# A change to a kernel

A Trainium2 kernel in raw Bass. Each change is traced through the code before it is run; then its result is given, and at the end why.

## The inputs

From the reference program:

~~~python
kernel_name = 'mk_lm_tower_d2_tok_ids768_r4_55d991'
~~~

The reference program's inputs, by name, type and shape:

~~~text
x: int32 [32, 128]
mask_BS_i1_0: int32 [32, 128]
L0_tok_tok_w: float32 [30522, 192]
L0_tok_pos_w: float32 [128, 192]
L0_tok_type_w: float32 [2, 192]
L0_tok_gamma: float32 [192]
L0_tok_beta: float32 [192]
L0_attn_Wq: float32 [192, 192]
L0_attn_Wk: float32 [192, 192]
L0_attn_Wv: float32 [192, 192]
L0_ffn_phi: float32 [64, 16, 192]
L0_ffn_ln_g: float32 [64, 192]
L0_ffn_ln_b: float32 [64, 192]
L0_ffn_w1: float32 [64, 192, 384]
L0_ffn_b1: float32 [64, 384]
L0_ffn_w2: float32 [64, 384, 192]
L0_ffn_b2: float32 [64, 192]
L1_attn_w_qkv: float32 [576, 192]
L1_attn_w_proj: float32 [192, 192]
L1_attn_b_proj: float32 [192]
L1_ffn_router_w: float32 [192, 8]
L1_ffn_w1: float32 [8, 192, 768]
L1_ffn_b1: float32 [8, 768]
L1_ffn_w2: float32 [8, 768, 192]
L1_ffn_b2: float32 [8, 192]
~~~

## The kernel

This version passes the check below. Parts that the changes do not touch are left out, as marked.

~~~python
from contextlib import ExitStack
import concourse.bass as bass
from concourse import mybir
import numpy as np
F32 = mybir.dt.float32
F32R = mybir.dt.float32r
I32 = mybir.dt.int32
ALU = mybir.AluOpType
ACT = mybir.ActivationFunctionType
AX_X = mybir.AxisListType.X
ds = bass.ds
P = 128
NB = 32
D = 192
DR = D - P
GB = 4
# ... lines 17 to 19 left out
NS = NE0 * SP_E
NC = NS // P
# ... lines 22 to 24 left out
NE1 = 8
H1 = 768
CAP = P * NB // NE1
# ... lines 28 to 35 left out
        last = pe.matmul(out, w, m, start=n == 0, stop=n == len(pairs) - 1, **kw)
    return last
def keep_busy(pe, T, out, n):
    for _ in range(n):
        pe.matmul(out, T["spare"][:, 0:P], T["spare"][:], start=True, stop=True)
# ... lines 41 to 43 left out
class Steps:
    def __init__(self, eng, sem, turn=0, per_turn=0, start=0):
        self.eng, self.sem, self.base, self.n, self.per_turn = eng, sem, turn * per_turn + start, 0, per_turn
    def did(self, ins):
        ins.then_inc(self.sem, 1)
        self.n += 1
        return ins
    def wait(self):
        self.eng.wait_ge(self.sem, self.base + self.n)
    def wait_apart(self):
        wait_apart(self.eng, self.sem, self.base + self.n)
    def link(self, ins):
        self.did(ins)
        self.wait()
    def mark(self, ins):
        self.did(ins)
# ... lines 60 to 73 left out
def tower_program(nc, ins, out):
    with ExitStack() as ctx:
        al = Alloc(nc, ctx)
        T = {}
# ... lines 78 to 82 left out
        T["bank"] = ctx.enter_context(nc.psum_tensor("bank", [P, 8, 512], F32))
        T["xs"] = nc.dram_tensor("slot_sums", [NS, NB, 1 + D], F32, kind="Internal").ap()
        T["lg"] = nc.dram_tensor("slot_logits", [NB, P, NC, P], F32, kind="Internal").ap()
# ... lines 86 to 88 left out
        T["xm"] = nc.dram_tensor("routed_inputs", [NE1 * CAP, TAG + D], F32, kind="Internal").ap()
# ... lines 90 to 93 left out
        with ExitStack() as c1:
# ... lines 95 to 110 left out
            with ExitStack() as c3:
# ... lines 112 to 115 left out
                with ExitStack() as c4:
                    large = ExpertLoads(Alloc(nc, c4), al, "e1", NE1, H1, T["xm"], ins["w1_1"], ins["b1_1"],
# ... lines 118 to 122 left out
class ExpertLoads:
    def __init__(self, sb_of, sem_of, name, n_exp, hid, rows, w1, b1T, w2, ln=None):
# ... lines 125 to 134 left out
        if ln is not None:
            self.sums = [sb(f"slot_sums{u}", [P, 4, 1 + D]) for u in range(2)]
# ... lines 137 to 150 left out
        else:
            self.slots = [sb(f"slot_outputs_then_w1_part{k}", [P, NC * (D + 1)]) for k in range(2)]
# ... lines 153 to 178 left out
    def first_stats(self, dve, u):
        wait_apart(dve, self.rows_in[u], 16)
        st = Steps(dve, self.ln_steps, u, 9)
        s = self.sums[u][:, :, 0]
        for j in range(4):
            st.did(dve.bn_stats(self.st6[:, j, :], self.sums[u][:, j, 1:]))
        st.did(dve.scalar_tensor_tensor(self.eps_s2[u][:], s, EPS, s, ALU.mult, ALU.mult))
        st.wait_apart()
        for j in range(4):
            st.did(dve.bn_aggr(self.mv[u][:, j, :], self.st6[:, j, :]))
        st.wait()
# ... lines 190 to 193 left out
    def first_norm(self, dve, u):
        dve.wait_ge(self.rstd_ready, u + 1)
        for j in range(4):
            last = dve.tensor_scalar(self.rows[u][:, j, 0:D], self.sums[u][:, j, 1:], self.mv[u][:, j, 0:1],
                                     self.rs[u][:, j:j + 1], ALU.subtract, ALU.mult)
# ... lines 199 to 220 left out
    def first_split(self, dve, minus_upper):
        dve.wait_ge(self.x_hi_ready, 1)
        dve.tensor_tensor(self.xlo[0][:], self.xf[:, 0, :], self.xhi[0][:, 0, :].bitcast(F32), ALU.subtract)
        dve.scalar_tensor_tensor(self.xst[0][:], self.xhi[0][:, 1, :].bitcast(F32), minus_upper[:, 0:1],
                                 self.xf[:, 1, :], ALU.mult, ALU.add).then_inc(self.x_split, 1)
        dve.wait_ge(self.w1_hi_ready, 1)
        dve.tensor_tensor(self.w1lo[0][:], self.w1raw[0][:], self.w1hi[0][:].bitcast(F32), ALU.subtract
# ... lines 228 to 233 left out
class CombineLoads:
    def __init__(self, sb_of, sem_of, T, ins):
        sb, sem = sb_of.sb, sem_of.sem
        self.T, self.ins = T, ins
        self.lg = [sb(f"slot_logits{u}", [P, NC, P]) for u in range(2)]
# ... lines 239 to 242 left out
        self.rank, self.numbers = sb("rank", [P, NE1]), sb("token_numbers", [P, NB])
        self.cT = sb("combineT", [P, NC, P])
        self.W_in, self.tables_in, self.router_in = sem("qkv_weights_in"), sem("attn1_tables_in"), sem("router_in")
        self.lg_in = [sem(f"slot_logits_in{u}") for u in range(2)]
        self.W_hi_ready, self.W_split = sem("W_hi_ready"), sem("W_split")
        self.C_ready, self.C_exp = sem("C_ready"), sem("C_exp")
# ... lines 249 to 252 left out
    def sync(self, sp):
# ... lines 254 to 256 left out
        for u in range(3):
            sp.wait_ge(self.T["kept_stored"][u], 16 * ((NG * NC // 2 + 2 - u) // 3))
# ... lines 259 to 264 left out
        sp.dma_start(self.rank[:], ins["rank"].partition_broadcast(P)).then_inc(self.router_in, 16)
        sp.dma_start(self.numbers[:], ins["numbers"]).then_inc(self.router_in, 16)
    def scalar(self, act):
# ... lines 268 to 270 left out
        act.activation(self.cT[:], self.lg[0][:], ACT.Exp).then_inc(self.C_exp, 1)
    def vector(self, dve):
        dve.wait_ge(self.lg_in[0], 32)
        dve.tensor_tensor(self.lg[0][:], self.lg[0][:], self.nmb[0][:].unsqueeze(1).broadcast_to([P, NC, P]), ALU.add
                          ).then_inc(self.C_ready, 1)
        dve.wait_ge(self.W_hi_ready, 1)
        dve.tensor_tensor(self.Wlo[:], self.Wraw[:], self.Whi[:].bitcast(F32), ALU.subtract).then_inc(self.W_split, 1)
def tower_phase(nc, ins, T, small):
    with ExitStack() as ctx:
        al = Alloc(nc, ctx)
        sb, sem = al.sb, lambda n: al.sem(f"tower_{n}")
        bank, ident, h, half = T["bank"], T["ident"], T["h"], T["half"]
# ... lines 283 to 309 left out
        nmx, ssum, rinv = sb("neg_max", [P, GB]), sb("exp_sum", [P, GB]), sb("inv_sum", [P, GB])
# ... lines 311 to 344 left out
        def run_maxes(n):
            return n // NC * (NC - 1) + n % NC
        def kept_columns(n):
            return kept[:, n // 2 % 3, :, n % 2, :]
        def each_slot(slot):
            def group(g):
                return g if 0 <= g < NG else None
            def column(n):
                return n if 0 <= n < NG * NC else None
            for t in range(NG + 4):
                for s in range(NC if t < NG + 3 else 2):
                    n = (t - 3) * NC + s + 3
                    slot(t, s, group(t), group(t - 1), group(t - 2), column(n), column(n - 1), column(n - 2),
                         group(t - 4))
        with nc.Block() as block:
            @block.sync
            def _(sp):
# ... lines 362 to 376 left out
                for r in range(NE1 * CAP // (4 * P)):
                    sp.dma_start(xm[r], zero).then_inc(T["xm_filled"], 16)
                small.load_first_weights(sp)
                def slot(t, s, e, a, x, n0, n1, n2, f):
                    if n0 is not None and n0 % 2:
                        g, c = divmod(n0 - 1, NC)
# ... lines 383 to 385 left out
                    if n2 is not None:
                        g, c = divmod(n2, NC)
# ... lines 388 to 390 left out
                    if t == LAST and s == 2:
                        for g in range(NG - 3, NG):
                            sp.wait_ge(stored[g * NC % 3], 16 * (g * NC // 3 + 1))
# ... lines 394 to 444 left out
            def _(dve):
                st = Steps(dve, vector_steps)
                def norm_stats(g, st6, mv, ve, ready):
                    for j in range(GB):
                        st.did(dve.bn_stats(st6[:, j, :], hrow(g, j)))
                    st.wait_apart()
                    for j in range(GB):
                        st.did(dve.bn_aggr(mv[:, j, :], st6[:, j, :]))
                    st.wait()
                    dve.tensor_scalar(ve[:], mv[:, :, 1], EPS, None, ALU.add).then_inc(ready, 1)
                def add_types(e):
                    for j in range(GB):
                        st.did(dve.scalar_tensor_tensor(typed[:, j, :], T["dtype"][:],
                                                        T["maskf"][:, e * GB + j:e * GB + j + 1], T["pos0"][:],
                                                        ALU.mult, ALU.add))
                    st.wait()
                    dve.wait_ge(gathered[e], 16 * GB)
                    st.did(dve.tensor_tensor(h[:, e * GB:(e + 1) * GB, :], h[:, e * GB:(e + 1) * GB, :], typed[:],
                                             ALU.add))
                def embed(e, s):
# ... lines 465 to 469 left out
                    if s == 1:
                        for j in range(GB):
                            st.did(dve.scalar_tensor_tensor(hrow(e, j), hrow(e, j), mv[:, j, 0:1], T["gamma"][:],
                                                            ALU.subtract, ALU.mult))
                        if e == 0:
                            dve.wait_ge(M_hi_ready, 1)
                            dve.tensor_tensor(Mlo[:], T["M"][:], Mhi[:].bitcast(F32), ALU.subtract
                                              ).then_inc(M_split, 1)
                    if s == 2:
                        dve.wait_ge(erstd, 2 * e + 1)
                        st.wait()
                        for j in range(GB):
                            st.did(dve.scalar_tensor_tensor(hrow(e, j), hrow(e, j), rs[:, j:j + 1], T["beta"][:],
                                                            ALU.mult, ALU.add))
                    if s == 3:
                        st.wait_apart()
                        norm_stats(e, st6, mv, ve, evar)
                        if e == 0:
                            dve.wait_ge(Wv_hi_ready, 1)
                            dve.tensor_tensor(Wvlo[:], T["Wv"][:], Wvhi[:].bitcast(F32), ALU.subtract
                                              ).then_inc(Wv_split, 1)
                    if s == 4:
                        dve.wait_ge(erstd, 2 * e + 2)
                        past(dve, xT_done, 2 * e)
                        for j in range(GB):
                            last = dve.tensor_scalar(xn[:, j, 0:D], hrow(e, j), mv[:, j, 0:1], rs[:, j:j + 1],
                                                     ALU.subtract, ALU.mult)
# ... lines 497 to 500 left out
                def attn(a, s):
                    if s == 0:
                        dve.wait_ge(xT_hi_ready, a + 1)
                        past(dve, v_done, 2 * a)
                        dve.tensor_tensor(xTlo[:], xT[:, 0, :], xThi[:, 0, :].bitcast(F32), ALU.subtract)
                        dve.scalar_tensor_tensor(xTboth[:], xThi[:, 1, :].bitcast(F32), T["minus_upper"][:, 0:1],
                                                 xT[:, 1, :], ALU.mult, ALU.add).then_inc(xT_split, 1)
                    if s == 3:
# ... lines 509 to 512 left out
                        dve.tensor_reduce(nmx[:], sm[:], AX_X, ALU.max, negate=True).then_inc(score_max, 1)
                    if s == 7:
                        dve.wait_ge(exp_done, a + 1)
                        st.link(dve.reciprocal(rinv[:], ssum[:]))
                        for k, b in ((0, b4), (1, b7)):
                            dve.wait_ge(av_done, 2 * a + k + 1)
                            for j in range(2):
                                r = hrow(a, 2 * k + j)
                                last = dve.scalar_tensor_tensor(r, pair(b)[:, j, :], rinv[:, 2 * k + j:2 * k + j + 1],
                                                                r, ALU.mult, ALU.add)
                            last.then_inc(h_ready, 1)
                def slot_input(x, s):
# ... lines 525 to 527 left out
                    if s == 1:
                        dve.wait_ge(xrstd, x + 1)
                        past(dve, sums_done, NC * (x - 2))
                        xx = x3[x % 3]
                        for j in range(GB):
                            last = dve.tensor_scalar(xx[:, j, 1:1 + D], hrow(x, j), xmv[:, j, 0:1], xrs[:, j:j + 1],
                                                     ALU.subtract, ALU.mult)
                        st.link(last)
                        dve.tensor_copy(xx[:, :, 1 + D:], xx[:, :, 1 + P:1 + D]).then_inc(x3_ready, 1)
                    if s == 3:
                        dve.wait_ge(x_hi_took, 2 * x + 1)
                        dve.tensor_tensor(T["x_lo"][x % 2][:], b5, T["x_hi"][x % 2][:].bitcast(F32),
                                          ALU.subtract).then_inc(x_lo_ready, 1)
                    if s == 4:
                        dve.wait_ge(x_hi_took, 2 * x + 2)
                        dve.scalar_tensor_tensor(T["x_hi_over_lo"][x % 2][:], xhi1[:].bitcast(F32),
                                                 T["minus_upper"][:, 0:1], b5, ALU.mult, ALU.add).then_inc(x_split, 1)
                def running_max(n):
                    d, c = divmod(n, NC)
# ... lines 547 to 550 left out
                    if c == 1:
                        past(dve, mT_done, d - 1)
                        so_far = kept_columns(n - 1)
                    else:
                        dve.wait_ge(run_max_ready, run_maxes(n - 1))
                        so_far = group4(rm)
                    dve.tensor_tensor(group4(rm), so_far, kept_columns(n), ALU.max).then_inc(run_max_ready, 1)
                def phi_squared(k):
                    st.link(dve.tensor_tensor(phi_sq, T[f"phiT{k}"][:], T[f"phiT{k}"][:], ALU.mult))
                    norm = T["phi_norm"][:, k, :]
                    st.link(dve.tensor_reduce(norm, phi_sq.rearrange("d (n p) -> d p n", p=SP_E), AX_X, ALU.add))
                    dve.tensor_scalar(norm, norm, EPS_PHI, None, ALU.add).then_inc(phi_squares, 1)
                def phi_normed(k):
                    dve.wait_ge(phi_powed, k + 1)
                    phi = T[f"phiT{k}"][:].rearrange("d (n p) -> d n p", p=SP_E)
                    dve.tensor_tensor(phi, phi, T["phi_norm"][:, k:k + 1, :].broadcast_to([P, NE0, SP_E]),
                                      ALU.mult).then_inc(phi_scaled, 1)
                def phi_lo(k):
                    dve.wait_ge(phi_hi_ready, k + 1)
                    dve.tensor_tensor(T[f"phi_lo{k}"][:], T[f"phiT{k}"][:], T[f"phi_hi{k}"][:].bitcast(F32),
                                      ALU.subtract).then_inc(phi_ready, 1)
                def slot(t, s, e, a, x, n0, n1, n2, f):
                    if n0 is not None:
                        dve.wait_ge(logits, n0 + 1)
                        past(dve, exped, n0 - 1)
                        dve.tensor_reduce(nmc[:, n0 % 2, :], group4(logits_bank(n0)), AX_X, ALU.max,
# ... lines 577 to 579 left out
                    if s == 1 and f is not None:
                        dve.wait_ge(mT_done, f + 1)
                        dve.tensor_reduce(T["nm"][:, f * GB:(f + 1) * GB], group4(b5), AX_X, ALU.max,
# ... lines 583 to 625 left out
                dve.memset(zero[:, :, 1:2], float(NB * P)).then_inc(zeroed, 1)
                dve.wait_ge(tables_in, 6 * 16)
                st.did(dve.tensor_tensor(T["pos0"][:], T["pos0"][:], type0[:], ALU.add))
                st.did(dve.tensor_tensor(T["dtype"][:], type1[:], type0[:], ALU.subtract))
# ... lines 630 to 633 left out
            def _(act):
# ... lines 635 to 653 left out
                def evict(e_before, e, a, x, s):
# ... lines 655 to 666 left out
                    if s == 3 and x is not None:
                        past(act, logits, NC * (x - 1))
# ... lines 669 to 687 left out
                def keep_logits(n):
                    if n == 2:
                        act.wait_ge(T["xm_filled"], 16 * NE1 * CAP // (4 * P))
# ... lines 691 to 702 left out
                def slot(t, s, e, a, x, n0, n1, n2, f):
# ... lines 704 to 711 left out
                    if s == 3 and a is not None:
                        act.wait_ge(score_max, a + 1)
                        past(act, pT_done, a)
                        for j in range(GB):
                            last = act.activation(ex[:, j, :], sm[:, j, :], ACT.Exp, bias=nmx[:, j:j + 1],
# ... lines 717 to 731 left out
            def _(pe):
                idle_bank = bank[:, 2, :]
                pe.wait_ge(T["spare_set"], 1)
                keep_busy(pe, T, idle_bank, 14)
# ... lines 736 to 740 left out
                keep_busy(pe, T, idle_bank, 48)
# ... lines 742 to 802 left out
                def turn_max(f):
                    pe.wait_ge(run_max_ready, (f + 1) * (NC - 1))
# ... lines 805 to 809 left out
                def logits_of(n):
                    d, c = divmod(n, NC)
# ... lines 812 to 829 left out
                def slot_sums(n):
                    pe.wait_ge(disp_ready, n + 1)
                    past(pe, stage_ready, n)
                    for j in range(GB):
                        last = pe.matmul(U[:, j // 2, j % 2, :], disp[:, n % 2, j * P:(j + 1) * P],
                                         x3[n // NC % 3][:, j, 0:1 + D], start=True, stop=True)
                    last.then_inc(sums_done, 1)
                def slot(t, s, e, a, x, n0, n1, n2, f):
                    if (a == 0 and s != 1) or (a == 1 and s in (0, 2, 4)):
                        keep_busy(pe, T, idle_bank, 6 if (s, a) in ((0, 0), (5, 0), (0, 1)) else 3)
# ... lines 840 to 845 left out
                    if n2 is not None:
                        slot_sums(n2)
# ... lines 848 to 867 left out
                    if t == LAST and s == 6:
                        keep_busy(pe, T, b5, 6)
                each_slot(slot)
                keep_busy(pe, T, bank[:, 6, :], 4)
                pe.wait_ge(nm_ready, NG)
                pe.transpose(b5[0:NB, 0:P], T["nm"][:], ident[:]).then_inc(nm_turned, 1)
                keep_busy(pe, T, bank[:, 6, :], 4)
        return al
def past(eng, sem, value, wait=None):
    if not isinstance(value, int) or value > 0:
        if wait:
            wait(eng, sem, value)
        else:
            eng.wait_ge(sem, value)
def expert_phase(nc, T, name, L, dst, b2, act_fn, sem_of, routed_to=None, then=None):
# ... lines 883 to 886 left out
    with ExitStack() as ctx:
        sb = lambda n, *a: Alloc(nc, ctx).sb(f"{name}_{n}", *a)
        sem = lambda n: sem_of.sem(f"{name}_{n}")
        bank, ident = T["bank"], T["ident"]
# ... lines 891 to 934 left out
        with nc.Block() as block:
            @block.sync
            def _(sp):
# ... lines 938 to 964 left out
                if not routed:
                    for k in range(3):
                        sp.wait_ge(T["sums_stored"][k], 16 * ((NG * NC + 2 - k) // 3))
                    sp.wait_ge(T["xm_filled"], 16 * NE1 * CAP // (4 * P))
# ... lines 969 to 1001 left out
            def _(pe):
# ... lines 1003 to 1041 left out
                if routed:
                    idle_bank = bank[:, 7, :]
                    keep_busy(pe, T, idle_bank, 4)
                    turn_rows(0, 0)
                    keep_busy(pe, T, idle_bank, 4)
                    turn_rows(1, 1)
                each_pair(pe, turn)
                if not routed:
                    keep_busy(pe, T, hbank(0, 0), 20)
# ... lines 1051 to 1118 left out
            def _(dve):
                def split_x(n, u):
                    dve.wait_ge(x_hi_ready, n + 1)
                    dve.tensor_tensor(xlo[u][:], xf[:, 0, :], f32(xhi[u][:, 0, :]), ALU.subtract)
                    dve.scalar_tensor_tensor(xst[u][:], f32(xhi[u][:, 1, :]), lo_sign[:, 0:1], xf[:, 1, :],
                                             ALU.mult, ALU.add).then_inc(x_split, 1)
                def w1_lo(n, u):
                    dve.wait_ge(w1_hi_ready, n + 1)
                    dve.tensor_tensor(w1lo[u][:], w1raw[u][:], f32(w1hi[u][:]), ALU.subtract).then_inc(w1_split, 1)
                def slot_stats(n, u):
# ... lines 1129 to 1131 left out
                    for j in range(4):
                        st.did(dve.bn_stats(st6[:, j, :], sums[u][:, j, 1:]))
                    st.did(dve.scalar_tensor_tensor(eps_s2[u][:], s, EPS, s, ALU.mult, ALU.mult))
                    st.wait_apart()
                    for j in range(4):
                        st.did(dve.bn_aggr(mv[u][:, j, :], st6[:, j, :]))
                    st.wait()
                    dve.tensor_tensor(ve[u][:], mv[u][:, :, 1], eps_s2[u][:], ALU.add).then_inc(var_ready, 1)
                def slot_norm(n, u):
                    dve.wait_ge(rstd_ready, n + 1)
                    past(dve, turned, 2 * (n - 1))
                    for j in range(4):
                        last = dve.tensor_scalar(rows[u][:, j, 0:D], sums[u][:, j, 1:], mv[u][:, j, 0:1],
                                                 rs[u][:, j:j + 1], ALU.subtract, ALU.mult)
# ... lines 1146 to 1171 left out
                def gate(n, u, i):
                    dve.wait_ge(tags_in[u], 16 * (i + 1))
                    dve.tensor_copy(numbers[u][:], tags[u][:, :, 1:2])
                    for k in range(2):
                        js = slice(2 * k, 2 * k + 2)
                        dve.wait_ge(act_steps, 2 * n + k + 1)
                        dve.tensor_tensor(ysum[u][:, js, :], stage[u][:, js, :],
                                          tags[u][:, js, 0:1].broadcast_to([P, 2, D]), ALU.mult).then_inc(gated, 1)
# ... lines 1180 to 1186 left out
def combine_phase(nc, ins, T, out, early, large, sem_of):
    with ExitStack() as ctx:
        al = Alloc(nc, ctx)
        sb, sem = al.sb, sem_of.sem
        bank, ident, h, half = T["bank"], T["ident"], T["h"], T["half"]
        lg, nmb, cT, Whi, Wlo = early.lg, early.nmb, early.cT, early.Whi, early.Wlo
        cos, sin, rank, numbers = early.cos, early.sin, early.rank, early.numbers
        ysb = [w[:].rearrange("p (c d) -> p c d", c=NC) for w in large.slots]
# ... lines 1195 to 1204 left out
        nmx = sb("head_neg_max", [P, 4, 3])
# ... lines 1206 to 1212 left out
        rw0, rw1 = sb("router0", [P, NE1]), sb("router1", [P, NE1])
        upto, ones = sb("upto", [P, P]), sb("ones", [P, P])
        limit, so_far = sb("expert_limit", [P, NE1]), sb("counted_so_far", [P, 2, NE1])
        nlm, lx = sb("router_neg_max", [P, 2]), sb("router_less_max", [P, 2, NE1])
        lex, lsum = sb("router_exp", [P, 2, NE1]), sb("router_sum", [P, 2])
        ranked, first = sb("ranked", [P, 2, NE1]), sb("first", [P, 2])
        onehot_tile, over = sb("onehot", [P, 2, NE1]), sb("over_limit", [P, 2, NE1])
        onehot = onehot_tile[:]
        rows8, row_f = sb("row_by_expert", [P, 2, NE1]), sb("row_of_token", [P, 2])
        to_i = [sb(f"to_i{k}", [P, 2], I32) for k in range(3)]
        tables_in, router_in, lg_in = early.tables_in, early.router_in, early.lg_in
        ys_in = [sem(f"slot_out_in{u}") for u in range(2)]
        out_stored, steps = sem("out_stored"), sem("combine_vector_steps")
        scattered = [sem(f"scattered{k}") for k in range(3)]
        S = {n: sem(n) for n in (
            "ones_set", "padded", "pool_tables", "router_cleared", "Y_done",
            "h2_ready", "ln4_var", "ln4_rstd", "ln5_var", "ln5_rstd", "x4_ready", "x4T_done", "x4_hi_ready", "x4_split",
            "qk_done", "v_done", "v_took", "rope_ready", "qkT_done", "qk_took",
            "S_done", "head_max", "S_exp", "pT_done", "pT_took", "o_ready", "einv_ready", "head_out_done", "einvT_done", "einvT_took",
            "p_done", "h3_ready", "x5_ready", "x5T_done", "x5T_took", "router_done", "logits_read",
            "router_exped", "chosen", "counted", "counts_read", "placed", "numbered")}
        S.update(W_split=early.W_split, C_ready=early.C_ready, C_exp=early.C_exp)
# ... lines 1235 to 1237 left out
        router_out = bank[:, 7, 0:2 * P].rearrange("p (j e) -> p j e", e=P)[:, :, 0:NE1]
        counts_out = bank[:, 7, 0:2 * NE1].rearrange("p (j e) -> p j e", e=NE1)
# ... lines 1240 to 1253 left out
        with nc.Block() as block:
            @block.sync
            def _(sp):
                def load_logits(b):
                    past(sp, S["C_exp"], b - 1)
                    early.load_logits(sp, b)
                def load_outputs(b):
                    past(sp, S["Y_done"], b - 1)
                    sp.dma_start(ysb[b % 2][:, :, 0:D], T["ys"][:, b, :].rearrange("(c p) d -> p c d", p=P)
                                 ).then_inc(ys_in[b % 2], 16)
# ... lines 1264 to 1280 left out
            def _(pool):
                for u in range(2):
                    pool.memset(ysb[u][:, :, D:], 1.0).then_inc(S["ones_set"], 1)
                pool.memset(qk[:], 0.0).then_inc(S["padded"], 1)
                for u in range(2):
                    pool.memset(vs[u][:], 0.0).then_inc(S["ones_set"], 1)
# ... lines 1287 to 1290 left out
                def turn(t, u, n, y, q, a, p, r, z, w):
                    if w is not None:
                        pool.wait_ge(S["placed"], w + 1)
                        pool.wait_ge(S["numbered"], w + 1)
                        for j in range(2):
                            pool.indirect_dma_start(
                                out=T["xm"], out_offset=bass.IndirectOffsetOnAxis(ap=to_i[w % 3][:, j:j + 1], axis=0),
                                in_=x5[w % 3][:, j, :], in_offset=None, bounds_check=NE1 * CAP - 1,
                                oob_is_err=False).then_inc(scattered[w % 3], 16)
                    if y is not None:
                        rsqrt(0, y)
                    if p is not None:
                        rsqrt(1, p)
                    if t == 1:
                        pool.memset(upto[:], 1.0).then_inc(S["pool_tables"], 1)
                        pool.memset(ones[:], 1.0).then_inc(S["pool_tables"], 1)
                        pool.wait_ge(S["pool_tables"], 2)
                        pool.affine_select(out=upto[:], in_=upto[:], compare_op=ALU.is_ge, fill=0.0, base=0,
                                           pattern=[[1, P]], channel_multiplier=-1).then_inc(S["pool_tables"], 1)
                    if z is not None:
                        if z == 0:
                            pool.wait_ge(router_in, 64)
                        past(pool, scattered[z % 3], 32 * (z // 3))
                        pool.tensor_copy(x5[z % 3][:, :, 1:2], numbers[:, 2 * z:2 * z + 2].unsqueeze(2)
                                         ).then_inc(S["numbered"], 1)
                each_turn(turn)
                for k in range(3):
                    pool.wait_ge(scattered[k], 32 * ((NPAIR + 2 - k) // 3))
            @block.tensor
            def _(pe):
                def heads_of(o, c, done):
# ... lines 1322 to 1342 stand in the diff
                        pe.wait_ge(S["x4_split"], q + 1)
                        past(pe, S["qk_took"], q)
                        past(pe, S["einvT_took"], q - 1)
                        heads_of(bank[:, 2, 0:2 * D], slice(0, 2 * D), "qk_done")
                    if p is not None:
                        if p == 0:
                            pe.wait_ge(tables_in, 48)
                        pe.wait_ge(S["o_ready"], p + 1)
                        matmuls(pe, projected, [(oT[:, g * P:(g + 1) * P], Wp[:, g, :]) for g in range(2)]
                                ).then_inc(S["p_done"], 1)
                    if r is not None:
                        bank7_free(pe, a, r, z)
                        pe.wait_ge(S["x5_ready"], 2 * r + 2)
                        for j in range(2):
                            for k in range(2):
                                last = pe.transpose(bank[:, 7, (2 * j + k) * P:(2 * j + k + 1) * P],
                                                    x5[r % 3][:, j, TAG + k * DR:TAG + k * DR + P], ident[:])
                        last.then_inc(S["x5T_done"], 1)
                    if z is not None:
                        bank7_free(pe, a, r, z)
                        if z == 0:
                            pe.wait_ge(S["pool_tables"], 3)
                        pe.wait_ge(S["chosen"], z + 1)
                        matmuls(pe, bank[:, 7, 0:2 * NE1], [(upto[:], onehot_tile[:].rearrange("p j e -> p (j e)")),
                                                            (ones[:], so_far[:].rearrange("p j e -> p (j e)"))]
                                ).then_inc(S["counted"], 1)
                    if a is not None:
                        pe.wait_ge(S["S_exp"], 4 * a + 4)
                        for k in range(3):
                            for m in range(4):
                                s, g = divmod(k * 4 + m, 3)
                                last = pe.transpose(bank[:, 4 + k, m * P:(m + 1) * P], pr[:, s, g, :], ident[:])
                            last.then_inc(S["pT_done"], 1)
                    if q is not None:
                        pe.wait_ge(S["rope_ready"], q + 1)
                        past(pe, S["h3_ready"], q - 1)
                        for k in (1, 0):
                            for g in range(3):
                                last = pe.transpose(
                                    bank[:, 2 - k, g * P:(g + 1) * P],
                                    qk[:, k * NH + 4 * g:k * NH + 4 * g + 4, :].rearrange("p a d -> p (a d)"),
                                    ident[:])
                        last.then_inc(S["qkT_done"], 1)
                    if r is not None:
                        if r == 0:
                            pe.wait_ge(router_in, 64)
                        pe.wait_ge(S["x5T_took"], r + 1)
                        for j in range(2):
                            last = matmuls(pe, bank[:, 7, j * P:j * P + NE1],
# ... lines 1392 to 1399 stand in the diff
                        last.then_inc(S["x4T_done"], 1)
                    if q is not None:
                        past(pe, S["v_took"], q)
                        heads_of(bank[:, 3, 0:D], slice(2 * D, 3 * D), "v_done")
                        pe.wait_ge(S["qk_took"], q + 1)
                        if a is not None:
                            pe.wait_ge(S["pT_took"], 3 * a + 3)
                        if r is not None:
                            pe.wait_ge(S["logits_read"], r + 1)
                        if z is not None:
                            pe.wait_ge(S["counts_read"], z + 1)
                        for g in range(3):
                            gs = slice(g * P, (g + 1) * P)
                            for s in range(4):
                                rows = slice(32 * s, 32 * s + HD)
                                last = pe.matmul(bank[:, 4 + s, gs], kqT[rows, 1, gs], kqT[rows, 0, gs],
                                                 start=True, stop=True)
                                if g == 2:
                                    last.then_inc(S["S_done"], 1)
                    if a is not None:
                        past(pe, S["qk_took"], min(t, NB))
                        pe.wait_ge(S["einv_ready"], a + 1)
                        for g in range(2):
                            last = pe.transpose(bank[:, 2, g * P:(g + 1) * P], einv_wide[:, g, :], ident[:])
                        last.then_inc(S["einvT_done"], 1)
                        pe.wait_ge(S["pT_took"], 3 * a + 3)
                        pe.wait_ge(S["v_took"], a + 1)
                        past(pe, S["h3_ready"], t - 2)
                        if t > NB:
                            keep_busy(pe, T, bank[:, 3, :], 4)
                        for first, step, rows, start, stop in ((0, 2, 0, True, False), (1, 2, 0, False, True),
                                                               (8, 1, 1, True, True)):
                            for k in range(4):
                                head = first + step * k
                                last = pe.matmul(bank[32 * k:32 * k + 32, 1, rows * P:(rows + 1) * P], vs[u][:, head, :],
                                                 pT[:, head % 4, head // 4, :], start=start, stop=stop)
                        last.then_inc(S["head_out_done"], 1)
                each_turn(turn)
                keep_busy(pe, T, bank[:, 3, :], 20)
            @block.scalar
            def _(act):
                def exp_combine(b):
                    act.wait_ge(S["C_ready"], b + 1)
                    past(act, S["Y_done"], b)
                    act.activation(cT[:], lg[b % 2][:], ACT.Exp).then_inc(S["C_exp"], 1)
# ... lines 1445 to 1451 stand in the diff
                                                      bias=nmx[:, s, g:g + 1], accum_out=esum[:, s, g:g + 1])
                            last.then_inc(S["S_exp"], 1)
                    if r is not None:
                        act.wait_ge(S["x5T_done"], r + 1)
                        past(act, S["router_done"], r)
                        act.activation(x5T[:].rearrange("p j k t -> p (j k t)"), bank[:, 7, :], ACT.Copy
                                       ).then_inc(S["x5T_took"], 1)
                    if z is not None:
                        act.wait_ge(S["logits_read"], z + 1)
                        act.activation(lex[:], lx[:], ACT.Exp).then_inc(S["router_exped"], 1)
                    if a is not None:
                        for k in range(3):
                            act.wait_ge(S["pT_done"], 3 * a + k + 1)
                            past(act, S["head_out_done"], a)
                            act.activation(pT[:].rearrange("p s g n -> p (s g n)")[:, k * 512:(k + 1) * 512],
                                           bank[:, 4 + k, :], ACT.Copy).then_inc(S["pT_took"], 1)
                    if q is not None:
# ... lines 1469 to 1479 stand in the diff
                        past(act, S["o_ready"], a)
                        act.activation(einvT[:], head_inv, ACT.Copy).then_inc(S["einvT_took"], 1)
                    if q is not None:
                        if q == 0:
                            act.wait_ge(S["ones_set"], 4)
                        act.wait_ge(S["v_done"], q + 1)
                        past(act, S["head_out_done"], q - 1)
                        by_halves = vs[1 - u][:].rearrange("p (i b) (e d) -> p i (b e) d", b=2, e=2)
                        act.activation(by_halves[:, :, 0:4:3, :],
                                       bank[:, 3, 0:D].rearrange("p (i b d) -> p i b d", b=2, d=HD), ACT.Copy).then_inc(S["v_took"], 1)
                    if t in (NB + 2, NB + 3):
                        k = t - NB - 2
                        act.wait_ge(large.w1_in[k], 48)
                        act.activation(large.w1hi[k][:], large.w1raw[k][:], ACT.Copy).then_inc(large.w1_hi_ready, 1)
                act.wait_ge(S["router_cleared"], 1)
                act.dma_start(rw0[:], ins["router"][0:P]).then_inc(router_in, 16)
                act.dma_start(rw1[DR:P, :], ins["router"][P:D]).then_inc(router_in, 16)
                each_turn(turn)
                for k in range(3):
                    act.wait_ge(scattered[k], 32 * ((NPAIR + 2 - k) // 3))
                large.load_rows(act, 1, 1)
            @block.vector
            def _(dve):
                st = Steps(dve, steps)
                def less_max(b):
                    dve.wait_ge(lg_in[b % 2], 32 * (b // 2 + 1))
                    dve.tensor_tensor(lg[b % 2][:], lg[b % 2][:], nmb[b % 2][:].unsqueeze(1)
                                      .broadcast_to([P, NC, P]), ALU.add).then_inc(S["C_ready"], 1)
                def read_logits(r):
                    dve.wait_ge(S["router_done"], r + 1)
                    past(dve, S["router_exped"], r)
                    st.link(dve.tensor_reduce(nlm[:], router_out, AX_X, ALU.max, negate=True))
                    dve.tensor_tensor(lx[:], router_out, nlm[:].unsqueeze(2).broadcast_to([P, 2, NE1]), ALU.add
                                      ).then_inc(S["logits_read"], 1)
                def read_counts(z):
                    dve.wait_ge(S["counted"], z + 1)
                    st.did(dve.tensor_tensor(so_far[:, 0, :], so_far[:, 1, :], onehot[:, 1, :], ALU.add))
                    st.link(dve.tensor_tensor(over[:], counts_out, limit[:].unsqueeze(1).broadcast_to([P, 2, NE1]),
                                              ALU.is_ge))
                    dve.scalar_tensor_tensor(rows8[:], over[:], float(NE1 * CAP), counts_out, ALU.mult, ALU.add
                                             ).then_inc(S["counts_read"], 1)
                def widen():
                    dve.tensor_copy(einv_wide[:, 0, :].rearrange("p (g s d) -> p g s d", g=2, s=4),
                                    einv[:, :, 0:2].rearrange("p s g -> p g s").unsqueeze(3)
                                    .broadcast_to([P, 2, 4, HD]))
# ... lines 1525 to 1536 stand in the diff
                        dve.wait_ge(S["counts_read"], w + 1)
                        st.did(dve.tensor_tensor(rows8[:], rows8[:], onehot, ALU.mult))
                        dve.wait_ge(S["router_exped"], w + 1)
                        part = st.mark(dve.tensor_reduce(lsum[:], lex[:], AX_X, ALU.add))
                    if z is not None:
                        dve.wait_ge(S["logits_read"], z + 1)
                        choice = st.mark(dve.scalar_tensor_tensor(ranked[:], lx[:], 0.0, rank[:].unsqueeze(1)
                                                                  .broadcast_to([P, 2, NE1]), ALU.is_equal, ALU.mult))
                    if p is not None:
                        dve.wait_ge(S["head_out_done"], p + 1)
                        past(dve, S["p_done"], p)
                        dve.wait_ge(S["einvT_took"], p + 1)
                        dve.tensor_tensor(oT[:], head_out, einvT[:], ALU.mult).then_inc(S["o_ready"], 1)
                    if w is not None:
                        dve.wait_ge(steps, part)
                        part = st.mark(dve.tensor_reduce(row_f[:], rows8[:], AX_X, ALU.add))
                        st.did(dve.reciprocal(x5[w % 3][:, :, 0:1], lsum[:].unsqueeze(2)))
                    if z is not None:
                        dve.wait_ge(steps, choice)
                        choice = st.mark(dve.tensor_reduce(first[:], ranked[:], AX_X, ALU.max))
                    if n is not None:
                        less_max(n)
                    if w is not None:
                        st.wait()
                        dve.tensor_copy(to_i[w % 3][:], row_f[:]).then_inc(S["placed"], 1)
                    if z is not None:
                        dve.wait_ge(steps, choice)
                        choice = st.mark(dve.tensor_tensor(onehot, ranked[:], first[:].unsqueeze(2)
                                                           .broadcast_to([P, 2, NE1]), ALU.is_equal))
                    if y is not None:
                        dve.wait_ge(S["Y_done"], y + 1)
                        inverse = st.mark(dve.reciprocal(cinv[:], bank[:, 0, D:D + 1]))
                    if z is not None:
                        dve.wait_ge(steps, choice)
                        dve.tensor_tensor(so_far[:, 1, :], so_far[:, 0, :], onehot[:, 0, :], ALU.add
                                          ).then_inc(S["chosen"], 1)
                    if y is not None:
                        dve.wait_ge(steps, inverse)
                        dve.scalar_tensor_tensor(h[:, y, :], bank[:, 0, 0:D], cinv[:, 0:1], h[:, y, :],
                                                 ALU.mult, ALU.add).then_inc(S["h2_ready"], 1)
                    if q is not None:
# ... lines 1578 to 1585 left out
                        st.did(dve.tensor_tensor(straight[:], src, cos[:], ALU.mult))
                    if y is not None:
                        wait_apart(dve, S["h2_ready"], y + 1)
                        stats4 = st.mark(dve.bn_stats(st6[:, 0, :], h[:, y, :]))
                    if q is not None:
                        st.did(dve.tensor_tensor(cp[:, :, 0:1], pairs[:, :, 1:2], sp_[:, :, 0:1], ALU.mult))
# ... lines 1592 to 1594 left out
                    if q is not None:
                        turned = st.mark(dve.tensor_tensor(cp[:, :, 1:2], pairs[:, :, 0:1], sp_[:, :, 1:2], ALU.mult))
# ... lines 1597 to 1614 left out
                    if y is not None:
                        dve.wait_ge(S["ln4_rstd"], y + 1)
                        past(dve, S["x4T_done"], y)
                        dve.tensor_scalar(x4[:, 0:D], h[:, y, :], mv[:, 0, 0:1], rs[:, 0:1], ALU.subtract, ALU.mult)
                        dve.tensor_scalar(x4[:, D:], h[:, y, P:D], mv[:, 0, 0:1], rs[:, 0:1], ALU.subtract, ALU.mult
# ... lines 1620 to 1630 left out
                    if z is not None:
                        read_counts(z)
                    if r is not None:
                        read_logits(r)
                    if y is not None:
                        dve.wait_ge(S["x4_hi_ready"], y + 1)
                        past(dve, S["v_done"], y)
                        dve.tensor_tensor(x4lo[:], x4T[:, 0:P], x4hi[:, 0:P].bitcast(F32), ALU.subtract)
                        dve.scalar_tensor_tensor(x4both[:], x4hi[:, P:2 * P].bitcast(F32), T["minus_upper"][:, 0:1],
                                                 x4T[:, P:2 * P], ALU.mult, ALU.add).then_inc(S["x4_split"], 1)
                    if p is not None:
                        dve.wait_ge(S["ln5_rstd"], p + 1)
                        past(dve, scattered[p // 2 % 3], 32 * (p // 6))
                        dve.tensor_scalar(x5[p // 2 % 3][:, p % 2, TAG:], h[:, p, :], mv[:, 1, 0:1], rs[:, 1:2],
                                          ALU.subtract, ALU.mult).then_inc(S["x5_ready"], 1)
                    if t in (NB + 3, NB + 4):
                        k = t - NB - 3
                        dve.wait_ge(large.w1_hi_ready, k + 1)
                        dve.tensor_tensor(large.w1lo[k][:], large.w1raw[k][:], large.w1hi[k][:].bitcast(F32),
                                          ALU.subtract).then_inc(large.w1_split, 1)
                dve.memset(rw1[:], 0.0).then_inc(S["router_cleared"], 1)
                dve.wait_ge(S["ones_set"], 4)
# ... lines 1653 to 1663 stand in the diff
    return np.ascontiguousarray(b.reshape(b.shape[0], -1, P).transpose(2, 1, 0))
def host_layout(inputs):
    a = {k: np.asarray(v) for k, v in inputs.items()}
    return {
        "ids": np.ascontiguousarray(a["x"].T), "mask": np.ascontiguousarray(a["mask_BS_i1_0"].T),
        "tok": a["L0_tok_tok_w"], "pos": a["L0_tok_pos_w"], "type": a["L0_tok_type_w"],
        "gamma": a["L0_tok_gamma"], "beta": a["L0_tok_beta"],
        "WqT": np.ascontiguousarray(a["L0_attn_Wq"].T), "WkT": np.ascontiguousarray(a["L0_attn_Wk"].T),
        "Wv": a["L0_attn_Wv"],
        "ln_g": np.ascontiguousarray(a["L0_ffn_ln_g"].T), "ln_b": np.ascontiguousarray(a["L0_ffn_ln_b"].T),
        "Wqkv": np.ascontiguousarray(a["L1_attn_w_qkv"].T), "Wproj": projection_parts(a["L1_attn_w_proj"].T, a["L1_attn_b_proj"]),
        "router": a["L1_ffn_router_w"],
        "numbers": np.ascontiguousarray(np.arange(NB * P, dtype=np.float32).reshape(NB, P).T),
        "rank": np.arange(NE1, 0, -1, dtype=np.float32), **rope_tables(),
        "w1_0": a["L0_ffn_w1"], "w2_0": a["L0_ffn_w2"], "b2_0": a["L0_ffn_b2"],
        "b1_0": hidden_bias(a["L0_ffn_b1"]),
        "w1_1": a["L1_ffn_w1"], "w2_1": a["L1_ffn_w2"], "b2_1": a["L1_ffn_b2"],
        "b1_1": hidden_bias(a["L1_ffn_b1"]),
        "phiT": np.ascontiguousarray(a["L0_ffn_phi"].reshape(NS, D).T),
    }
def projection_parts(w, b):
    t = np.zeros((2, P, D), np.float32)
# ... lines 1686 to 1698 left out
def kernel(**inputs):
# ... lines 1700 to 1703 left out
    ins = {n: nc.dram_tensor(f"in_{n}", v.shape, mybir.dt.from_np(v.dtype), kind="ExternalInput").ap()
# ... lines 1705 to 1709 left out
~~~

## The check

Each version is built for the chip and then run in the instruction-level simulator with its race detector on. The run must end, and the outputs must be finite and agree with the reference within bounds. A version can fail by a data race, a semaphore race, a deadlock, NaN or inf, wrong values, a read of memory that it has not written, or a refusal by the build. The simulator fills memory that was never written with NaN and refuses most reads of bytes that still belong to an earlier tile.

## Change 1, to the kernel above

~~~diff
--- before.py
+++ after.py
@@ -1322,21 +1322,22 @@
                     matmuls(pe, o, [
                         (x4hi[:, 0:P], Whi[:, 0, c]), (x4hi[:, 0:P], Wlo[:, 0, c]), (x4lo[:], Whi[:, 0, c]),
                         (x4both[:], Whi[:, 1, c]), (x4both[:], Wlo[:, 1, c])]).then_inc(S[done], 1)
+                def slot_sums(b):
+                    pe.wait_ge(ys_in[b % 2], 16 * (b // 2 + 1))
+                    pe.wait_ge(S["C_exp"], b + 1)
+                    past(pe, S["h2_ready"], b)
+                    for c in range(NC):
+                        last = pe.matmul(bank[:, 0, 0:D + 1], cT[:, c, :], ysb[b % 2][:, c, :],
+                                         start=c == 0, stop=c == NC - 1)
+                    last.then_inc(S["Y_done"], 1)
                 def turn(t, u, n, y, q, a, p, r, z, w):
                     if t >= NB + 2:
                         keep_busy(pe, T, bank[:, 3, :], 6)
-                    if y is not None:
-                        if y == 0:
-                            keep_busy(pe, T, bank[:, 6, :], 18)
-                            pe.wait_ge(S["ones_set"], 4)
-                        pe.wait_ge(ys_in[u], 16 * (y // 2 + 1))
-                        pe.wait_ge(S["C_exp"], y + 1)
-                        past(pe, S["h2_ready"], y)
-                        past(pe, S["x4_split"], y)
-                        for c in range(NC):
-                            last = pe.matmul(bank[:, 0, 0:D + 1], cT[:, c, :], ysb[u][:, c, :],
-                                             start=c == 0, stop=c == NC - 1)
-                        last.then_inc(S["Y_done"], 1)
+                    if y == 0:
+                        keep_busy(pe, T, bank[:, 6, :], 18)
+                        pe.wait_ge(S["ones_set"], 4)
+                    if y is not None and y != 1:
+                        slot_sums(y)
                     if q is not None:
                         if q == 0:
                             pe.wait_ge(S["W_split"], 1)
@@ -1392,8 +1393,11 @@
                                            [(x5T[:, j, 0, :], rw0[:]), (x5T[:, j, 1, :], rw1[:])])
                         last.then_inc(S["router_done"], 1)
                     if t < 2:
-                        keep_busy(pe, T, bank[:, 6, :], 10)
+                        keep_busy(pe, T, bank[:, 6, :], 5 + 5 * t)
+                    if y == 0:
+                        slot_sums(1)
                     if y is not None:
+                        past(pe, S["x4_split"], y)
                         pe.wait_ge(S["x4_ready"], y + 1)
                         for k in range(2):
                             last = pe.transpose(x4T[:, k * P:(k + 1) * P], x4[:, k * P:(k + 1) * P], ident[:])
@@ -1445,7 +1449,7 @@
                 def turn(t, u, n, y, q, a, p, r, z, w):
                     if a is not None:
                         for s in range(4):
-                            act.wait_ge(S["head_max"], 4 * a + s + 1)
+                            act.wait_ge(S["head_max"], 2 * a + s // 2 + 1)
                             past(act, S["einv_ready"], a)
                             for g in range(3):
                                 last = act.activation(pr[:, s, g, :], bank[:, 4 + s, g * P:(g + 1) * P], ACT.Exp,
@@ -1469,11 +1473,13 @@
                         act.wait_ge(S["qkT_done"], q + 1)
                         past(act, S["S_done"], 4 * q)
                         act.activation(kqT[:], bank[:, 1:3, 0:3 * P], ACT.Copy).then_inc(S["qk_took"], 1)
+                    if n == 1:
+                        exp_combine(1)
                     if y is not None:
                         act.wait_ge(S["x4T_done"], y + 1)
                         past(act, S["v_done"], y)
                         act.activation(x4hi[:], x4T, ACT.Copy).then_inc(S["x4_hi_ready"], 1)
-                    if n is not None:
+                    if n is not None and n != 1:
                         exp_combine(n)
                     if a is not None:
                         act.wait_ge(S["einvT_done"], a + 1)
@@ -1525,12 +1531,18 @@
                     dve.tensor_copy(einv_wide[:, 1, :].rearrange("p (s d) -> p s d", s=4),
                                     einv[:, :, 2:3].broadcast_to([P, 4, 2 * HD])).then_inc(S["einv_ready"], 1)
                 def turn(t, u, n, y, q, a, p, r, z, w):
+                    if t == 3:
+                        dve.wait_ge(router_in, 64)
+                        dve.tensor_scalar(limit[:], rank[:], float(NE1 + 1), -float(CAP), ALU.subtract, ALU.mult)
+                        st.did(dve.tensor_scalar(so_far[0:1, 0, :], rank[0:1, :], float(NE1), -float(CAP),
+                                                 ALU.subtract, ALU.mult))
+                        st.wait()
                     if a is not None:
                         past(dve, S["S_exp"], 4 * a)
-                        for k in range(4):
-                            dve.wait_ge(S["S_done"], 4 * a + k + 1)
-                            dve.tensor_reduce(nmx[:, k, :], bank[:, 4 + k, 0:3 * P]
-                                              .rearrange("p (g n) -> p g n", g=3), AX_X, ALU.max,
+                        for k in range(2):
+                            dve.wait_ge(S["S_done"], 4 * a + 2 * k + 2)
+                            dve.tensor_reduce(nmx[:, 2 * k:2 * k + 2, :], bank[:, 4 + 2 * k:6 + 2 * k, 0:3 * P]
+                                              .rearrange("p s (g n) -> p s g n", g=3), AX_X, ALU.max,
                                               negate=True).then_inc(S["head_max"], 1)
                     if w is not None:
                         past(dve, scattered[w % 3], 32 * (w // 3))
@@ -1653,11 +1665,6 @@
                 for u in range(2):
                     dve.memset(vs[u][:, 8, HD:HD + 1], 1.0)
                 st.did(dve.memset(so_far[:], 0.0))
-                dve.wait_ge(router_in, 64)
-                dve.tensor_scalar(limit[:], rank[:], float(NE1 + 1), -float(CAP), ALU.subtract, ALU.mult)
-                st.wait()
-                st.did(dve.tensor_scalar(so_far[0:1, 0, :], rank[0:1, :], float(NE1), -float(CAP), ALU.subtract,
-                                         ALU.mult))
                 st.wait()
                 each_turn(turn)
 def hidden_bias(b):
~~~

### Trace

1. The hunks in order.
- H1 (PE): the bank 0 group becomes `slot_sums(b)`, indexed `b % 2` in place of `u`. It is skipped for y = 1, and the `x4_split` wait leaves it.
- H2 (PE): `keep_busy` on bank 6 runs `5 + 5 * t` times. `slot_sums(1)` is issued in the y = 0 turn. `past(pe, S["x4_split"], y)` now stands before the `x4T` transposes.
- H3 (ACT): the `head_max` threshold becomes `2 * a + s // 2 + 1`.
- H4 (ACT): `exp_combine(1)` moves ahead of the `x4hi` copy; touches `cT`, `lg[1]`, `C_exp`, `Y_done`.
- H5 (DVE): the `router_in` wait and the `limit` and `so_far[0:1, 0, :]` writes appear at t == 3. Four reduces over banks 4 to 7 become two over bank pairs, into `nmx`.
- H6 (DVE prologue): the same wait and writes are removed, with one `st.wait()`.

2. Counts in `slot_sums`. PE order is b = 0, 1 (both in the y = 0 turn), then 2 to 31. `Y_done` reaches b + 1 after block b, as before. `ys_in` thresholds: b = 0: `ys_in[0]` 16; b = 1: `ys_in[1]` 16; b = 2: `ys_in[0]` 32; b = 31: `ys_in[1]` 256. The early call needs `ysb[1]` while `u` belongs to y = 0, and `b % 2` gives that. `each_turn` is left out, so u = y % 2 is taken from the old pairing of `ys_in[u]` with `y // 2 + 1`. `ones_set` ≥ 4 is still waited before both calls, covering the ones column. The indices hold.

3. Can early `slot_sums(1)` deadlock? It waits on three things.
- `h2_ready` ≥ 1: DVE in the y = 0 turn needs `Y_done` ≥ 1, already issued, and before it `less_max(n)`, which needs `lg_in` from the sync queue.
- `C_exp` ≥ 2: `CombineLoads.scalar` gives 1, `exp_combine(1)` gives 2. It waits for `C_ready` ≥ 2 (`less_max(1)`) and `Y_done` ≥ 1.
- `ys_in[1]` ≥ 16: `load_outputs(1)` has `past(sp, Y_done, 0)`, no wait. The order of the sync queue is left out.
In the old ACT order the `x4hi` copy waits on `x4T_done` ≥ 1, which PE now gives only after `slot_sums(1)`; with `exp_combine(1)` behind it that would be a cycle. H4 places `exp_combine(1)` first, which breaks it. `less_max(n)` precedes every DVE wait on `x4_hi_ready` in the turn. No printed wait closes a cycle.

4. Bank 0 and `x4T`. The moved `x4_split` wait raises the question of whether `x4T` shares bank 0 with the sums; its definition is left out. The printed uses: banks 1 and 2 hold qkT, head output and `einvT`, bank 3 v, banks 4 to 7 scores. If `x4T` lies in bank 0 (193 columns of sums plus 256 of `x4T` is 449 ≤ 512), the old wait kept the sums' writes away from DVE's `x4T` reads (`x4lo`, `x4both`), and through `x4_hi_ready` from ACT's copy. The Trainium skill, "PSUM — Partial Sum Buffer", states that two engines on one bank and quadrant collide even at disjoint columns.

5. Test for y ≥ 2. Of DVE's semaphores, `slot_sums(y)` now waits only for `h2_ready` ≥ y, raised by DVE in turn y − 1 before the `x4_split` increment to y in that same turn. The PE order in turn y is `slot_sums(y)`, then `pe.wait_ge(S["x4_split"], q + 1)`. With q = y − 1, which `past(dve, S["v_done"], y)` implies, that wait is `x4_split` ≥ y and comes after the sums. The last earlier PE wait on it, in turn y − 1, was ≥ y − 1. So sums y are unordered with ACT's and DVE's reads of `x4T` for y − 1. This is a bank conflict only if `x4T` is in bank 0.

6. Evidence on placement in the passing code. PE writes `x4T` for y after `x4_ready` ≥ y + 1, which follows DVE's bank 0 reads for y, so the old code is consistent with sharing. ACT's copy of `x4T` and DVE's reads are also serialised by `x4_hi_ready`. The old wait in the sums position is also explained without sharing: it was the one guard, for y = 1 and later, of the overwrite of `x4T`, earlier on the same queue. In the new code the transposes of y = 0 follow `slot_sums(1)`, and DVE reads `x4T` in turn 0 before reading bank 0 for y = 1, in order; ACT's copy precedes through `x4_hi_ready`. The printed lines neither place `x4T` in bank 0 nor exclude it. The suspicion stays open on an unseen line.

7. The `x4T` overwrite itself: `past(pe, S["x4_split"], y)` precedes the transposes, so readers of y − 1 are done. `cT` overwrite by `exp_combine(1)` waits for `Y_done` ≥ 1; `exp_combine(2)` for ≥ 2. Both closed.

8. `keep_busy` on bank 6 at t = 0 runs 5 matmuls, at t = 1 10, on the same target and position as before. No semaphore is involved.

9. `head_max`. DVE now adds 2 per a. a = 0: k = 0 waits for `S_done` ≥ 2 (banks 4, 5), k = 1 for ≥ 4 (banks 6, 7). `S_done` rises at g == 2 for s = 0 to 3, and "TensorE: Matmul & The Clock Gate" in the Trainium skill states matmuls complete in program order. While k = 0 reads banks 4 and 5, of the score banks PE writes only 6 and 7. ACT thresholds: a = 0: 1, 1, 2, 2; a = 31: 63, 63, 64, 64, the total being 64. Of the score banks, ACT on banks 4 and 5 overlaps DVE on 6 and 7 only. No other waiter on `head_max` is printed.

10. Operand shape. Input is [P, 2, 3, 128], steps 512, 128, 1 within the partition row of `bank`; output `nmx[:, 2k:2k+2, :]` is [P, 2, 3]. One PSUM input, fp32. "Advanced Engine Details and Errata" in the Trainium skill states that trn2 can read several banks in one instruction. The split of a contiguous 384 into 3 × 128 is valid.

11. The moved table block. The prologue keeps `st.did(dve.memset(so_far[:], 0.0))` and the final `st.wait()`, so the memset completes before the t == 3 write. `limit` = (rank − 9) × −512, `so_far` row 0 = (rank − 8) × −512, unchanged. First readers are the z steps: `so_far[:, 1, :]` from `so_far[:, 0, :]`, PE's count behind `chosen`, and `read_counts`. z trails y through q, a, p and r; `a == 0` needs scores from q, and r needs two p turns, so z = 0 comes after t = 3, and the block opens the turn in any case. `limit` carries no increment, but the next instruction's `st.wait()` follows it, as the closing prologue wait did before. `ranked` reads `rank` after the `router_in` wait. `st.wait()` at t == 3 targets base + n, raised by DVE alone. `router_in` reaches 64 from four DMAs issued outside the turns.

12. Weighing. Counts, cycles and operands close on printed lines. The one open risk is step 5: sums y into bank 0 against reads of `x4T`, a fault only under an unseen placement, where a bank conflict would follow on every y ≥ 2. On the printed lines the wait's purpose, guarding the `x4T` overwrite, is kept by `past(pe, S["x4_split"], y)` before the transposes. The riskiest new access is early `slot_sums(1)`, closed by `past(pe, S["h2_ready"], b)` and the moved `exp_combine(1)`. The forecast is a pass, with a data race as the alternative.

Verdict before the run: it passes the check (chance of passing: 62 in 100).

### Result

The version failed with a data race.

~~~text
PsumBankConflict: PSUM bank conflict (core 0): PE WRITE(bank) and the earlier DVE READ(bank) both use PSUM bank 0, partitions 0-31, and nothing orders them: the earlier instruction is DVE instruction #1885 and engine PE is only synchronized with DVE instructions through #1883.
Prior Instruction I-11358 : DVE TensorScalarPtr out=[dt.float32r@x4T_hi_over_lo_set:[[128, 128], [1, 128]]] in=[dt.float32@x4T_hi_set+128:[[256, 128], [1, 128]], dt.float32@minus_upper_set:[[1, 128], [1, 1]], dt.float32@bank_set+384:[[4096, 128], [1, 128]]] op0=AluOpType.mult reverse0=False op1=AluOpType.add reverse1=False apply_transpose=False is_tensor_scalar_addr=False is_scalar_tensor_tensor=True is_tensor_tensor_scan=False negate_second_output=False  update:S[x4_split]++1
Current Instruction I-6754 :  PE Matmult wait:S[h2_ready]>=2 out=[dt.float32@bank_set:[[4096, 128], [1, 193]]] in=[dt.float32@e1_slot_outputs_then_w1_part0_set:[[1544, 128], [1, 193]], dt.float32@combineT_set:[[1024, 128], [1, 128]]] start_tensor_calc=True stop_tensor_calc=False tile_size=(128, 128) tile_position=(0, 0) 
~~~

## Trying a fix

Step 5 found it: the PE Matmult waiting for h2_ready>=2 is slot_sums(2), unordered with DVE #1885, the x4_both read at bank+384 that raises x4_split to 2. PE knows DVE only through #1883. The repair must restore x4_split >= y before later sums, sparing early slot_sums(1).

~~~diff
--- before.py
+++ after.py
@@ -1338,4 +1338,5 @@
                         pe.wait_ge(S["ones_set"], 4)
                     if y is not None and y != 1:
+                        past(pe, S["x4_split"], y)
                         slot_sums(y)
                     if q is not None:
~~~

From y = 2 the sums again follow DVE's and, through x4_hi_ready, ACT's reads of x4T. The early sums for block 1 precede the first transposes on PE, and DVE reads them only after x4_hi_ready >= 1, so they need no such wait. The later wait still guards the transposes of y = 1. The restored wait existed before at this place, so a new cycle is unlikely; the left-out lines and the moved table block are the remaining risk. Chance of passing: 88 in 100.

The patched version passed the check.

The run confirms that the restored wait ends the bank conflict and closes no cycle; the patched version was not run on a chip. The patch cures the fault and gives up, for y of 2 and more, sums ahead of the `x4T` reads; early `slot_sums(1)` stays. "the x4_both read" should name `x4both`. The transposes of y = 1 are already guarded by `pe.wait_ge(S["x4_split"], q + 1)` with q = 0, so the later wait orders nothing more there. The passing run proves no hunk alone.

## Why change 1 failed

The deciding rule is in the Trainium skill, "PSUM — Partial Sum Buffer": two engines must not use one bank and quadrant at once, even at disjoint columns. In the passing kernel `past(pe, S["x4_split"], y)` stood before the sums and ordered them after the reads.

On a chip an overlap raises `PSUM_COLLISION` and gives readers mostly wrong data; whether the timing overlaps there is not run.

The trace in hindsight. Step 5 found the pair. Step 6 left it open but played it down, with the account that the old wait "was the one guard, for y = 1 and later, of the overwrite of `x4T`". That is false, and step 12 built its forecast of a pass on it. `pe.wait_ge(S["x4_split"], q + 1)`, which step 5 equated with ≥ y, already precedes the transposes. The old wait was therefore needed only by the sums, and step 12's "purpose ... is kept" fails with it.

"The printed lines neither place `x4T` in bank 0 nor exclude it" skipped an elimination. In the passing code the score matmuls in banks 4 to 7, the `einvT` and head writes in banks 2 and 1, and ACT's v copy from bank 3 have no printed wait against DVE's `x4T` reads. Bank 0 remains.

Step 5's claim about ACT is likely too wide: `exp_combine` follows the `x4hi` copy on ACT, and the sums wait on `C_exp`. It rests on n = y + 1, which the printed lines suggest but `each_turn`, left out, would settle.

To carry over. When a change moves a wait later on the PE queue, list the PSUM writes that now precede it and check them by bank, not by column, against the reads that the semaphore counts. If another wait already covers the supposed purpose, the moved wait may be guarding something else.
